# A change to a kernel

A Trainium2 kernel in Tile for eight cores. Each change is traced through the code before it is run; then its result is given, and at the end why.

## The reference

~~~python
import numpy as np
import jax
import jax.numpy as jnp
def _softmax(x, axis=-1):
    return jax.nn.softmax(x, axis=axis)
def _gelu(x):
    return jax.nn.gelu(x, approximate=True)
def _silu(x):
    return jax.nn.silu(x)
def _sigmoid(x):
    return jax.nn.sigmoid(x)
def _layernorm(x, axis=-1, eps=1e-05):
    m = jnp.mean(x, axis=axis, keepdims=True)
    v = jnp.var(x, axis=axis, keepdims=True)
    return (x - m) / jnp.sqrt(v + eps)
def _scatter_add(tgt, idx, src, axis=0):
    return tgt.at[idx].add(src)
def _segment_sum(src, seg, n):
    return jax.ops.segment_sum(src, seg, n)
kernel_name = 'mk_rec_standalone_d1_rec_r8_607844'
def setup_float32(seed: int=0):
    np.random.seed(seed)
    _w = jnp.asarray
    def _rec_inputs():
        import jax
        import jax.numpy as jnp
        _rk = jax.random.key(0)
        r_feature_emb = -0.000292821 + 1.00034 * jax.random.normal(jax.random.fold_in(_rk, 1), (2048, 32, 64), jnp.float32)
        return r_feature_emb
    r_feature_emb = _rec_inputs()
    def _L0_rec_setup():
        import jax, jax.numpy as jnp
        import numpy as np
        NUM_FIELDS = 32
        EMBED_DIM = 64
        INTERACT_DIM = NUM_FIELDS * (NUM_FIELDS - 1) // 2
        key = jax.random.key(0)
        k1, k2 = jax.random.split(key)
        feature_emb = jax.random.normal(k1, (256, NUM_FIELDS, EMBED_DIM), dtype=jnp.float32)
        std = float(np.sqrt(2.0 / (EMBED_DIM + EMBED_DIM)))
        bilinear_W = jax.random.normal(k2, (INTERACT_DIM, EMBED_DIM, EMBED_DIM), dtype=jnp.float32) * std
        return {'feature_emb': feature_emb, 'bilinear_W': bilinear_W}
    _L0_rec_all = _L0_rec_setup()
    _L0_rec_in = {k: v for k, v in _L0_rec_all.items() if k in ('bilinear_W',)}
    del _L0_rec_all
    return {'r_feature_emb': r_feature_emb, 'L0_rec_bilinear_W': _L0_rec_in['bilinear_W']}
def reference_float32(r_feature_emb, L0_rec_bilinear_W):
    import jax
    import jax.numpy as jnp
    def _L0_rec_ref(feature_emb, bilinear_W):
        import jax, jax.numpy as jnp
        import numpy as np
        NUM_FIELDS = 32
        EMBED_DIM = 64
        INTERACT_DIM = NUM_FIELDS * (NUM_FIELDS - 1) // 2
        nf = feature_emb.shape[1]
        i_idx, j_idx = jnp.triu_indices(nf, k=1)
        v_i = feature_emb[:, i_idx, :]
        v_j = feature_emb[:, j_idx, :]
        proj = jnp.einsum('bpd,pde->bpe', v_i, bilinear_W)
        return proj * v_j
    y = _L0_rec_ref(r_feature_emb, L0_rec_bilinear_W)
    return y
_drawn_inputs = setup_float32
def setup_float32(seed=0):
    import zlib
    import numpy as np
    out = dict(_drawn_inputs(seed))
    spreads = {}
    factors = {}
    for name, (base, spread) in spreads.items():
        noise = np.random.default_rng([zlib.crc32(name.encode()), seed]).standard_normal(out[name].shape)
        drawn = base * np.exp(spread * noise) if base else spread * noise
        out[name] = jnp.asarray(drawn.astype(out[name].dtype))
    for name, factor in factors.items():
        out[name] = (out[name] * factor).astype(out[name].dtype)
    return out
def setup_inputs():
    return {k: jnp.asarray(v).astype(jnp.bfloat16) for k, v in setup_float32(0).items()}
def reference(**inputs):
    out = reference_float32(**{k: v.astype(jnp.float32) for k, v in inputs.items()})
    return jax.tree.map(lambda v: v.astype(jnp.bfloat16), out)
~~~

## The kernel

This version passes the check below.

~~~python
from concourse import mybir
from concourse.libnrt import PhysicalAddress, get_dma_mask_from_physical, logical_to_physical_core_id
from concourse.masks import make_identity
NF, D = 32, 64
NP = NF * (NF - 1) // 2
OFF = [sum(NF - 1 - k for k in range(i)) for i in range(NF)]
T = 2
RP = 16
NB = 3
BF = mybir.dt.bfloat16
F32 = mybir.dt.float32
def input_shard_spec():
    return {"r_feature_emb": (("core_a", "core_b", "hbm"), None, None)}
def lowest(mask, n):
    got = 0
    for b in range(16):
        if mask >> b & 1 and got.bit_count() < n:
            got |= 1 << b
    assert got.bit_count() == n
    return got
def segments(p0, p1):
    segs = []
    for i in range(NF - 1):
        a, b = max(p0, OFF[i]), min(p1, OFF[i] + NF - 1 - i)
        if a < b:
            segs.append((i, i + 1 + a - OFF[i], a, b))
    return segs
def kernel(tc, ins, outs):
    nc = tc.nc
    x, w, out = ins["r_feature_emb"], ins["L0_rec_bilinear_W"], outs[0]
    wcol = {}
    ncol = [0, 0]
    for i in range(NF - 1):
        wcol[i] = ncol[i % 2]
        ncol[i % 2] += NF - 1 - i
    with (
        tc.sbuf_pool(name="const", bufs=1) as const,
        tc.sbuf_pool(name="mine", bufs=3) as minep,
        tc.psum_pool(name="ps", bufs=3) as ps,
        tc.psum_pool(name="pst", bufs=2) as pst,
    ):
        ident = const.tile([128, 128], BF, name="ident")
        make_identity(nc, ident[:])
        v = const.tile([128, T, NF, D], BF, name="v")
        vt = const.tile([128, T, NF // 2, 128], BF, name="vt")
        wt = const.tile([128, max(ncol), D], BF, name="wt")
        recv = [const.tile([128, 7, T, RP * D], BF, name=f"recv{k}") for k in range(NB)]
        for t in range(T):
            nc.scalar.dma_start(out=v[:, t], in_=x[t * 128:(t + 1) * 128])
        for i in range(NF - 1):
            n, h = NF - 1 - i, 64 * (i % 2)
            nc.scalar.dma_start(
                out=wt[h:h + 64, wcol[i]:wcol[i] + n, :],
                in_=w[OFF[i]:OFF[i] + n].rearrange("p d e -> d p e"),
            )
        for t in range(T):
            for g in range(4):
                pt = pst.tile([128, 4, 128], BF, name="pt")
                for q in range(4):
                    f = 2 * (4 * g + q)
                    nc.tensor.transpose(pt[:, q], v[:, t, f:f + 2, :].rearrange("p f d -> p (f d)"), ident[:])
                nc.scalar.copy(out=vt[:, t, 4 * g:4 * g + 4], in_=pt[:])
        with tc.collective(
            replica_groups=[list(range(8))], sems=2 * NB, shared_outs=[r[:] for r in recv]
        ) as cc:
            recv_sem, credit = cc.sems[:NB], cc.sems[NB:]
            for r in range(NP // RP):
                p0, k = r * RP, r % NB
                m = minep.tile([128, T, RP * D], BF, name="m")
                for t in range(T):
                    for i, j, a, b in segments(p0, p0 + RP):
                        n = b - a
                        h = 64 * (i % 2)
                        acc = ps.tile([128, RP * D], F32, name="acc")
                        for c in range(0, n, 8):
                            e = min(n, c + 8)
                            wc = wcol[i] + a - OFF[i]
                            nc.tensor.matmul(
                                acc[:, c * D:e * D],
                                lhsT=vt[h:h + 64, t, i // 2],
                                rhs=wt[h:h + 64, wc + c:wc + e, :].rearrange("p q e -> p (q e)"),
                                start=True, stop=True,
                            )
                        nc.vector.tensor_mul(
                            m[:, t, (a - p0) * D:(b - p0) * D],
                            acc[:, :n * D],
                            v[:, t, j:j + n, :].rearrange("p f d -> p (f d)"),
                        )
                for arm in tc.SwitchCoreId([mybir.EngineType.Pool, mybir.EngineType.SP], n=128):
                    rank, base = arm.logical % 8, arm.logical - arm.logical % 8
                    if rank == 0:
                        if r >= NB:
                            for s in range(1, 8):
                                pa = PhysicalAddress.from_phys(logical_to_physical_core_id(base + s, arm.node_id_4))
                                mask = get_dma_mask_from_physical(arm.pa.phys, pa.phys)
                                cc.remote_sem_update(
                                    credit[k], pid=pa.pnc, routing_id=pa.rid,
                                    dma_engine_mask=lowest(mask, 1), release=[recv[k][:]],
                                )
                        nc.sync.dma_start(
                            out=out[0:256, p0:p0 + RP, :].rearrange("(t p) q e -> p t (q e)", p=128),
                            in_=m[:],
                        )
                        cc.wait_inc(recv_sem[k], 8 * 7, acquire=[recv[k][:]])
                        nc.sync.dma_start(
                            out=out[256:2048, p0:p0 + RP, :].rearrange("(s p) q e -> p s (q e)", p=128),
                            in_=recv[k][:].rearrange("p s t f -> p (s t) f"),
                        )
                    else:
                        pa = PhysicalAddress.from_phys(logical_to_physical_core_id(base, arm.node_id_4))
                        mask = get_dma_mask_from_physical(arm.pa.phys, pa.phys)
                        if r >= NB:
                            cc.wait_inc(credit[k], 1, block_collective=True)
                        cc.remote_dma(
                            recv[k][:, rank - 1], m[:], remote_sem=recv_sem[k],
                            pid=pa.pnc, routing_id=pa.rid, dma_engine_mask=lowest(mask, 8),
                        )
~~~

## The check

Each version is built for the chip and then run in the instruction-level simulator with its race detector on. The run must end, and the outputs must be finite and agree with the reference within bounds. A version can fail by a data race, a semaphore race, a deadlock, NaN or inf, wrong values, a read of memory that it has not written, or a refusal by the build. The simulator fills memory that was never written with NaN and refuses most reads of bytes that still belong to an earlier tile. Tile gives a tile its slot at its first write; tiles of one tag take their slots in the order in which the code first writes them, while other ready work may be reordered; a deadlock over slots is found when the kernel is built. The race detector takes semaphore waits and drains, with what follows from them, as order. Queue order serves between TensorE's matmuls and transposes, except in the row-tile case below; on another engine it does not order a compute instruction's write after an earlier compute instruction's read, whatever the distance. It also counts as data races, when nothing orders them, two engines on one PSUM bank and 32-partition quadrant, reads included; two matmuls from different row tiles of one tiling mode into one bank and quadrant; and two Pool instructions in which different Q7 cores both read or both write the same 16 partitions, the cores being counted from each operand's start partition. A wait on an engine's compute instruction covers its earlier compute instructions. Most reads of SBUF or PSUM bytes last written under another tensor's name are refused, padding included.

## Change 1, to the kernel above

~~~diff
--- before.py
+++ after.py
@@ -2,11 +2,15 @@
 from concourse.libnrt import PhysicalAddress, get_dma_mask_from_physical, logical_to_physical_core_id
 from concourse.masks import make_identity
 NF, D = 32, 64
+OFF = [sum(NF - 1 - k for k in range(i)) for i in range(NF)]
 NP = NF * (NF - 1) // 2
-OFF = [sum(NF - 1 - k for k in range(i)) for i in range(NF)]
+NQ = NF // 2
 T = 2
-RP = 16
-NB = 3
+RP = 8
+NB = 8
+ROUNDS = [4, 4] + [8] * 61
+SEPARATE = 6
+AHEAD = 6
 BF = mybir.dt.bfloat16
 F32 = mybir.dt.float32
 def input_shard_spec():
@@ -28,90 +32,106 @@
 def kernel(tc, ins, outs):
     nc = tc.nc
     x, w, out = ins["r_feature_emb"], ins["L0_rec_bilinear_W"], outs[0]
-    wcol = {}
-    ncol = [0, 0]
-    for i in range(NF - 1):
-        wcol[i] = ncol[i % 2]
-        ncol[i % 2] += NF - 1 - i
+    start = [sum(ROUNDS[:r]) for r in range(len(ROUNDS))]
+    assert sum(ROUNDS) == NP
+    wbase = [sum(NF - 1 - 2 * k for k in range(q)) for q in range(NQ)]
+    first = [max(r for r in range(len(ROUNDS)) if start[r] <= OFF[2 * q]) for q in range(NQ)]
+    def wload(eng, i):
+        n, h, c = NF - 1 - i, 64 * (i % 2), wbase[i // 2]
+        return eng.dma_start(
+            out=wt[h:h + 64, c:c + n, :], in_=w[OFF[i]:OFF[i] + n].rearrange("p d e -> d p e")
+        )
     with (
         tc.sbuf_pool(name="const", bufs=1) as const,
-        tc.sbuf_pool(name="mine", bufs=3) as minep,
-        tc.psum_pool(name="ps", bufs=3) as ps,
+        tc.psum_pool(name="ps", bufs=5) as ps,
         tc.psum_pool(name="pst", bufs=2) as pst,
     ):
         ident = const.tile([128, 128], BF, name="ident")
+        v = const.tile([128, T, NF, D], BF, name="v")
+        vt = const.tile([128, NQ, T, 128], BF, name="vt")
+        wt = const.tile([128, NQ * NQ, D], BF, name="wt")
+        recv = [const.tile([128, 8 * T * RP * D], BF, name=f"recv{k}") for k in range(NB)]
         make_identity(nc, ident[:])
-        v = const.tile([128, T, NF, D], BF, name="v")
-        vt = const.tile([128, T, NF // 2, 128], BF, name="vt")
-        wt = const.tile([128, max(ncol), D], BF, name="wt")
-        recv = [const.tile([128, 7, T, RP * D], BF, name=f"recv{k}") for k in range(NB)]
-        for t in range(T):
-            nc.scalar.dma_start(out=v[:, t], in_=x[t * 128:(t + 1) * 128])
-        for i in range(NF - 1):
-            n, h = NF - 1 - i, 64 * (i % 2)
-            nc.scalar.dma_start(
-                out=wt[h:h + 64, wcol[i]:wcol[i] + n, :],
-                in_=w[OFF[i]:OFF[i] + n].rearrange("p d e -> d p e"),
-            )
-        for t in range(T):
-            for g in range(4):
-                pt = pst.tile([128, 4, 128], BF, name="pt")
-                for q in range(4):
-                    f = 2 * (4 * g + q)
-                    nc.tensor.transpose(pt[:, q], v[:, t, f:f + 2, :].rearrange("p f d -> p (f d)"), ident[:])
-                nc.scalar.copy(out=vt[:, t, 4 * g:4 * g + 4], in_=pt[:])
+        nc.sync.dma_start(out=v[:, 0], in_=x[0:128])
+        nc.sync.dma_start(out=v[:, 1], in_=x[128:256])
+        wload(nc.sync, 0)
+        wload(nc.sync, 1)
+        for q in range(NQ):
+            nc.gpsimd.memset(wt[64:128, wbase[q] + NF - 2 - 2 * q, :], 0.0)
+        warm = const.tile([128, 1], BF, name="warm")
+        nc.scalar.copy(out=warm[:], in_=ident[:, 0:1])
+        def transposes(q):
+            pt = pst.tile([128, T, 128], BF, name="pt")
+            for t in range(T):
+                nc.tensor.transpose(pt[:, t], v[:, t, 2 * q:2 * q + 2, :].rearrange("p f d -> p (f d)"), ident[:])
+            nc.scalar.copy(out=vt[:, q], in_=pt[:])
+        transposes(0)
+        muls = []
+        stores = []
+        sync = mybir.DependencyInfo(mybir.DependencyClass.Sync, mybir.DependencyReason.DATA)
         with tc.collective(
-            replica_groups=[list(range(8))], sems=2 * NB, shared_outs=[r[:] for r in recv]
+            replica_groups=[list(range(8))], sems=2 * NB + NQ - 1, shared_outs=[r[:] for r in recv] + [wt[:]]
         ) as cc:
-            recv_sem, credit = cc.sems[:NB], cc.sems[NB:]
-            for r in range(NP // RP):
-                p0, k = r * RP, r % NB
-                m = minep.tile([128, T, RP * D], BF, name="m")
+            recv_sem, credit, wsem = cc.sems[:NB], cc.sems[NB:2 * NB], [None] + cc.sems[2 * NB:]
+            for r, n in enumerate(ROUNDS):
+                p0, k = start[r], r % NB
+                slot = recv[k][:, :8 * T * n * D].rearrange("p (s t f) -> p s t f", s=8, t=T)
+                for q in range(1, NQ):
+                    if max(0, first[q] - 2) == r:
+                        transposes(q)
                 for t in range(T):
-                    for i, j, a, b in segments(p0, p0 + RP):
-                        n = b - a
-                        h = 64 * (i % 2)
+                    for i, j, a, b in segments(p0, p0 + n):
+                        h, c = 64 * (i % 2), wbase[i // 2] + a - OFF[i]
                         acc = ps.tile([128, RP * D], F32, name="acc")
-                        for c in range(0, n, 8):
-                            e = min(n, c + 8)
-                            wc = wcol[i] + a - OFF[i]
-                            nc.tensor.matmul(
-                                acc[:, c * D:e * D],
-                                lhsT=vt[h:h + 64, t, i // 2],
-                                rhs=wt[h:h + 64, wc + c:wc + e, :].rearrange("p q e -> p (q e)"),
-                                start=True, stop=True,
-                            )
-                        nc.vector.tensor_mul(
-                            m[:, t, (a - p0) * D:(b - p0) * D],
-                            acc[:, :n * D],
-                            v[:, t, j:j + n, :].rearrange("p f d -> p (f d)"),
+                        nc.tensor.matmul(
+                            acc[:, :(b - a) * D],
+                            lhsT=vt[h:h + 64, i // 2, t],
+                            rhs=wt[h:h + 64, c:c + b - a, :].rearrange("p q e -> p (q e)"),
+                            start=True, stop=True,
                         )
+                        mul = nc.vector.tensor_mul(
+                            slot[:, 0, t, (a - p0) * D:(b - p0) * D],
+                            acc[:, :(b - a) * D],
+                            v[:, t, j:j + b - a, :].rearrange("p f d -> p (f d)"),
+                        )
+                muls.append(mul)
+                loads = [q for q in range(1, NQ) if max(0, first[q] - AHEAD) == r]
+                sends = [q for q in range(1, NQ) if max(1, first[q] - AHEAD + 2) == r]
                 for arm in tc.SwitchCoreId([mybir.EngineType.Pool, mybir.EngineType.SP], n=128):
                     rank, base = arm.logical % 8, arm.logical - arm.logical % 8
                     if rank == 0:
                         if r >= NB:
-                            for s in range(1, 8):
-                                pa = PhysicalAddress.from_phys(logical_to_physical_core_id(base + s, arm.node_id_4))
-                                mask = get_dma_mask_from_physical(arm.pa.phys, pa.phys)
-                                cc.remote_sem_update(
-                                    credit[k], pid=pa.pnc, routing_id=pa.rid,
-                                    dma_engine_mask=lowest(mask, 1), release=[recv[k][:]],
-                                )
+                            cc.remote_sem_update_broadcast(credit[k], release=[slot[:, 1:8]])
+                        for q in sends:
+                            cc.wait_inc(wsem[q], 8, acquire=[wt[:, wbase[q]:wbase[q] + NF - 1 - 2 * q, :]])
+                        if r < SEPARATE:
+                            nc.sync.dma_start(
+                                out=out[0:256, p0:p0 + n, :].rearrange("(t p) q e -> p t (q e)", p=128),
+                                in_=slot[:, 0],
+                            )
+                        s = 1 if r < SEPARATE else 0
+                        cc.wait_inc(recv_sem[k], 8 * 7, acquire=[slot[:, 1:8]])
                         nc.sync.dma_start(
-                            out=out[0:256, p0:p0 + RP, :].rearrange("(t p) q e -> p t (q e)", p=128),
-                            in_=m[:],
-                        )
-                        cc.wait_inc(recv_sem[k], 8 * 7, acquire=[recv[k][:]])
-                        nc.sync.dma_start(
-                            out=out[256:2048, p0:p0 + RP, :].rearrange("(s p) q e -> p s (q e)", p=128),
-                            in_=recv[k][:].rearrange("p s t f -> p (s t) f"),
+                            out=out[256 * s:2048, p0:p0 + n, :].rearrange("(s p) q e -> p s (q e)", p=128),
+                            in_=slot[:, s:8].rearrange("p s t f -> p (s t) f"),
                         )
                     else:
                         pa = PhysicalAddress.from_phys(logical_to_physical_core_id(base, arm.node_id_4))
-                        mask = get_dma_mask_from_physical(arm.pa.phys, pa.phys)
+                        mask = lowest(get_dma_mask_from_physical(arm.pa.phys, pa.phys), 8)
+                        for q in loads:
+                            for i in (2 * q, 2 * q + 1):
+                                if i < NF - 1:
+                                    wload(nc.sync, i)
                         if r >= NB:
-                            cc.wait_inc(credit[k], 1, block_collective=True)
+                            cc.wait_inc(credit[k], 2, block_collective=True)
                         cc.remote_dma(
-                            recv[k][:, rank - 1], m[:], remote_sem=recv_sem[k],
-                            pid=pa.pnc, routing_id=pa.rid, dma_engine_mask=lowest(mask, 8),
+                            slot[:, rank], slot[:, 0], remote_sem=recv_sem[k],
+                            pid=pa.pnc, routing_id=pa.rid, dma_engine_mask=mask,
                         )
+                        for q in sends:
+                            if rank == 1 + q % 7:
+                                piece = wt[:, wbase[q]:wbase[q] + NF - 1 - 2 * q, :]
+                                cc.remote_dma(
+                                    piece, piece, remote_sem=wsem[q],
+                                    pid=pa.pnc, routing_id=pa.rid, dma_engine_mask=mask,
+                                )
~~~

### Trace

1. The diff, hunk by hunk.
 - Constants: `RP = 8`, `NB = 8`, `ROUNDS = [4, 4] + [8] * 61`, `SEPARATE = 6`, `AHEAD = 6`.
 - Head: `start`, `wbase`, `first` and `wload` replace `wcol`. The `mine` pool goes; `ps` has 5 buffers.
 - Tiles: `vt` is reindexed, `wt` has 256 columns, each `recv` is flat with eight shares, and `warm` is new.
 - Prologue: only weight pair 0 is loaded; Pool zeroes pad columns of `wt[64:128]`.
 - Collective: 31 semaphores; `wt` joins `shared_outs`.
 - Round body: products go to `slot[:, 0]`, and transposes are spread over the rounds.
 - Arms: broadcast credits, `wsem` waits, late weight loads, weight pieces sent to rank 0, and a merged store.

2. Index tables. 4+4+488 = 496 = `NP`. `start` is 0, 4, 8, 16, ..., 488 over 63 rounds. `wbase[q]` = q(32-q), so the pairs end at 256 = `NQ * NQ`. Pair 0 has 31 even and 30 odd columns, and the pad is column 30 of the upper half. For q=15, `wbase` is 255, row 30 has one column and row 31 has none; the pad is column 255. Pads and loads are disjoint and fill each piece.

3. Space. `ident` 256, `v` 8192, `vt` 8192, `wt` 32768, eight `recv` of 16384 = 131072, `warm` a few bytes: about 176 KiB per partition, well under 208 KiB. PSUM: five `acc` banks and two `pt` banks, seven of eight. A widest matmul is 8*64 = 512 fp32, one bank.

4. Does any matmul read `wt` or `vt` unwritten? `first[1]`: `OFF[2]` = 61, `start[8]` = 56, so round 8. Its transposes run in round 6, its loads in round 2, and its send in round 4. A middle pair, q=2: `OFF[4]` = 118, first in round 15, loaded in 9, sent in 11. The last, q=15: `OFF[30]` = 495, first in round 62, transposes in 60, load in 56, send in 58. On ranks 1 to 7 `wload(nc.sync, i)` writes the bytes. On rank 0 `cc.wait_inc(wsem[q], 8, acquire=[wt[:, wbase[q]:...]])` supplies them four rounds before use. The ranges agree exactly with `piece`.

5. Does a piece send read unset bytes or collide on rank 0? The sender `rank == 1 + q % 7` loaded that pair two rounds earlier, and its pad was set by the memset. On rank 0 the same memset is overwritten by the incoming piece; it stands before the collective, and `+ [wt[:]]` in `shared_outs` puts it ahead of the peers' writes. Rank 0 does not load pairs above 0 itself, so there is no second local writer.

6. Slot reuse across the change of width. Round 0 uses `recv0` with shares of 2*4*64 = 512 elements. Round 8 uses the same tile with shares of 1024. Its product therefore covers old shares 0 and 1. Can rank 0's vector write overtake the old store? The store reads old shares 1 to 7 of the same tile, elements 512 to 4095, and the separate store reads share 0; both overlap `slot[:, 0]` of round 8, so Tile orders the multiply after them. Remote bytes 1024 to 8191 are released by `release=[slot[:, 1:8]]`, which also overlaps the old store. On the senders, the `remote_dma` reading the old `slot[:, 0]` is the same tracked tensor.

7. Receive counts. Eight engines per sender and seven senders give 56 = `8 * 7`. Rounds 0 to 7 use eight different semaphores; round 8 returns to number 0 only after a credit that follows the wait and store of round 0. In round 62, k is 6, and its credit follows round 54's store. Each `wsem[q]` has one sender and one use, 8 increments against 8.

8. Credit count. The earlier code had one engine and waited for 1; now `remote_sem_update_broadcast(credit[k], ...)` meets `wait_inc(credit[k], 2, ...)`. The deciding line, how many increments the broadcast posts per peer, is left out. The matching constant was changed together with the call; nothing printed contradicts 2.

9. Can the waits form a cycle? Round 8 on rank 0: credit first, which needs round 0's store, then the receive wait. In round 11 it waits for `wsem[2]` after giving credit. The sender of pair 2, rank 3, waits for that credit, sends its data, then the piece. Neither side needs a later instruction of the other. Rank 0's matmul of round 15 comes after the wait in round 11.

10. Stores. With `s = 1` the destination has 14 row blocks against 7*2; with `s = 0`, 16 against 8*2. Row = 256*rank + 128*t + p, matching `slot` order. In rounds below 6 rank 0's rows are written by the separate store and omitted from the other; later only the merged one writes them.

11. PSUM and row tiles. `h` alternates 0 and 64, but each segment takes its own `acc` bank, and a reused bank waits for the multiply that read it. Multiplying has one PSUM input and one SBUF input, as the Trainium skill's PSUM page allows. Transposed pairs of bf16 are 128 wide, even and aligned.

12. Pool neighbours. The new memsets start at partition 64, so counted from there cores 0 to 3 write 64 to 127. `make_identity` may have used Pool over 0 to 127, where cores 4 to 7 hold those partitions. The bytes differ (`ident` against `wt`), but the check speaks of partitions. Which instructions `make_identity` issues, and whether Tile places a wait there, is not printed. The fifteen memsets agree with each other. This stays a residual risk, not a finding.

13. Weighing. No printed line yields a certain fault. The riskiest new access is the remote write of `piece` into rank 0's `wt`; `shared_outs=... + [wt[:]]` and the `wsem` acquire close it. Residual doubts are the Pool partitions of step 12 and the broadcast's count of step 8, in that order of meeting. The forecast is that the version should pass.

Verdict before the run: it passes the check (chance of passing: 66 in 100).

### Result

The version failed with a semaphore race.

~~~text
concourse.bass_interp.WorkerRaceCondition: Worker process crashed during simulation: 1 (exit code 1)
Worker 1 raised bass_rust.SemaphoreRace: SP (I-89521) waits for semaphore $115 collective_14_88 >= 14, which can be met by core 0 (I-3679) (incremented it to 2) and also by Pool (I-44677) (incremented it to 28): on hardware the wait may pass after either.
~~~

## Trying a fix

Semaphore index 14 is `credit[6]`, since `credit` starts at index `NB` = 8. Slot 6 returns in rounds 14, 22, 30, 38, 46, 54 and 62: seven credits of 2 make the 14 that SP awaits, likely at the kernel's end. The change replaced `remote_sem_update` to peers 1 to 7 with `remote_sem_update_broadcast`, which likely also adds 2 on rank 0 itself. That arm announces no credit, while the others announce 2, so the join pads rank 0 by 2 through Pool. Broadcasts and pads then give 14 + 14 = 28, Pool's figure; core 0's 2 is the first broadcast. Either source can meet the wait. Rank 0 must announce its own increment, which removes the pad. All eight credit slots share this line; restoring the peer loop would discard the broadcast.

~~~diff
--- before.py
+++ after.py
@@ -103,4 +103,5 @@
                         if r >= NB:
                             cc.remote_sem_update_broadcast(credit[k], release=[slot[:, 1:8]])
+                            cc.wait_inc(credit[k], 2)
                         for q in sends:
                             cc.wait_inc(wsem[q], 8, acquire=[wt[:, wbase[q]:wbase[q] + NF - 1 - 2 * q, :]])
~~~

Every arm now announces 2 per credit, so the join has nothing to pad and rank 0's total of 14 for slot 6 comes only from its seven broadcasts. The declaration executes nothing and names no buffer, so it adds no cycle inside the rounds. If the broadcast skipped its sender, the end wait would deadlock, but 28 speaks against that. The failure likely came at the end wait; a fault on another core could still be hidden. Chance of passing: 82 in 100.

The patched version was refused by the build.

~~~text
AssertionError: wait_inc needs a buffer in acquire= or acquire_for_writing=, or must execute (block_collective=True): otherwise nothing waits for the increment
~~~

### A second try, on top of the first

The run does not test the first cause: the build refused its patch, which fell short because `cc.wait_inc(credit[k], 2)` had neither a buffer nor `block_collective=True`, so nothing would wait for the increment. The semaphore race stands as counted: on `credit[6]`, seven broadcasts of 2 and seven pads of 2 give 28 where 14 is awaited, the broadcast likely reaching rank 0 as well. Rank 0 still has to announce 2 per round, now in an accepted form. The peers' line already shows one without a buffer: `cc.wait_inc(credit[k], 2, block_collective=True)`. It must stand after the broadcast, since a Pool wait in front would hold the signal that supplies its own count. An acquire of `slot[:, 1:8]` would also be accepted, but would lay a second acquire on the buffer that `recv_sem[k]` guards.

~~~diff
--- before.py
+++ after.py
@@ -103,5 +103,5 @@
                         if r >= NB:
                             cc.remote_sem_update_broadcast(credit[k], release=[slot[:, 1:8]])
-                            cc.wait_inc(credit[k], 2)
+                            cc.wait_inc(credit[k], 2, block_collective=True)
                         for q in sends:
                             cc.wait_inc(wsem[q], 8, acquire=[wt[:, wbase[q]:wbase[q] + NF - 1 - 2 * q, :]])
~~~

The announcement now executes, so the build should accept it, and equal arms need no pad. Each broadcast precedes the wait for its own 2, and the next broadcast on that slot comes after that wait, so counts 2 to 14 are ordered. Peers never need rank 0 to pass it before receiving the same broadcast, so no cycle appears. The remaining risks are a broadcast that skips its sender, which would deadlock, and a hidden fault elsewhere. Chance of passing: 83 in 100.

The patched version passed the check.

The last run confirms that announcing 2 on rank 0 in an executing form removes the race; the patched version was not run on a chip. The body of the broadcast is not printed, but if it skipped its sender, the executing wait on rank 0 would never be met. It cures the count. From round 8 on, the wait also holds rank 0's later signals until its own 2 has arrived, an overlap given up. No other printed place needs mending.

## Why change 1 failed

The rule is that an increment which a wait does not count must be ordered after that wait, or after the increments that it counts. On rank 0 the pads and the broadcasts bring 28 against 14, and no order holds one source behind the other or behind the wait. The join raises an arm that announced less to the largest count, and the end of the kernel waits for every announced count. The message shows the breach.

Before the change, `for s in range(1, 8)` never signalled rank 0. Padding was the only source there, so the same silent arm was harmless.

On a chip no printed data access on rank 0 depends on this count, but in the failing version the final wait may pass before the last broadcasts have landed; what would follow was not run.

The first try's refusal adds a rule of the build: `wait_inc` needs a buffer in `acquire=` or `acquire_for_writing=`, or it must execute.

The trace in hindsight. Step 8 went wrong. It asked how many increments the broadcast posts "per peer", and assumed the receivers were the seven peers of the old loop. The change itself gave the hint: `for s in range(1, 8)` named its targets, the broadcast names none, and the rank 0 arm has no `wait_inc` on `credit[k]`. The value 2 that step 8 doubted stands in the patched version, which passes. Step 7 counted the increments that `recv_sem` and `wsem` receive on rank 0, but not those of `credit`.

Step 6 writes "Remote bytes 1024 to 8191"; these are elements, in a tile of 8192 elements and 16384 bytes. Step 9 treats rank 0's `wait_inc` calls as waits in a queue; without `block_collective=True` they are declarations that execute nothing themselves. Its conclusion stands. The Pool doubt of step 12 did not decide the result, since the patched version keeps those memsets. Step 12 also miscounts them: `for q in range(NQ)` issues sixteen, not fifteen.

To carry over. When per-peer signals become a broadcast, check whether the sender is a receiver too, and count announced, padded and received increments of that semaphore on the sending core.
